# A change to a kernel

A Trainium2 kernel in raw Bass. Each change is traced through the code before it is run; then its result is given, and at the end why.

## The inputs

The reference program's inputs, by name, type and shape:

~~~text
x: float32 [16, 256, 256]
ctx_1024: float32 [16, 256, 256]
L0_xattn_gamma_media: float32 [256]
L0_xattn_beta_media: float32 [256]
L0_xattn_gamma_lat: float32 [256]
L0_xattn_beta_lat: float32 [256]
L0_xattn_Wq: float32 [256, 1024]
L0_xattn_bq: float32 [1024]
L0_xattn_Wkv: float32 [256, 2048]
L0_xattn_bkv: float32 [2048]
L0_xattn_Wo: float32 [1024, 256]
L0_xattn_bo: float32 [256]
L0_ffn_W1: float32 [1024, 256]
L0_ffn_b1: float32 [1024]
L0_ffn_W2: float32 [256, 1024]
L0_ffn_b2: float32 [256]
L0_ffn_scale: float32 []
L1_xattn_Wq_w: float32 [256, 256]
L1_xattn_Wq_b: float32 [256]
L1_xattn_Wk_w: float32 [256, 256]
L1_xattn_Wk_b: float32 [256]
L1_xattn_Wv_w: float32 [256, 256]
L1_xattn_Wv_b: float32 [256]
L1_ffn_Wg: float32 [8, 256, 256]
L1_ffn_Wu: float32 [8, 256, 256]
L1_ffn_Wd: float32 [8, 256, 256]
L1_ffn_Wr: float32 [256, 8]
L1_ffn_temperature: float32 [1]
~~~

## The kernel

This version passes the check below. Parts that the changes do not touch are left out, as marked.

~~~python
import concourse.bass as bass
from concourse import mybir
from contextlib import ExitStack
from dataclasses import dataclass
from typing import Any, Callable
F32 = mybir.dt.float32
F32R = mybir.dt.float32r
ACT = mybir.ActivationFunctionType
ALU = mybir.AluOpType
AX = mybir.AxisListType
P = 128
B = 16
S = 256
D = 256
ST = S // P
DC = D // P
# ... lines 17 to 64 left out
    def __init__(self, names, first, before=None, step=0, turn=None):
        self.names, self.first, self.before = names, first, before
# ... lines 67 to 78 left out
def latent_attention(nc, ctx, mem, x, ctx_in, x1, g_media, b_media, g_lat, b_lat, Wq, bq, Wkv, bkv, Wo, bo):
# ... lines 80 to 372 left out
    def vector(dve, other):
# ... lines 374 to 389 left out
        def norm_apply(b, k):
            src, dst = ((c_in, c_ln), (x_in, x_ln), (x_ln, x_ln2))[k]
            dve.wait_ge(rstd_ready, b * 3 + k + 1)
            for t in range(ST):
                last = nc.vector.tensor_scalar(dst[:, t, :], src[:, t, :], mv[:, k, t, 0:1],
                                               rstd[:, k, t:t + 1], ALU.subtract, ALU.mult)
            last.then_inc(ln_ready, 1)
# ... lines 397 to 412 left out
        norm_apply(0, 0)
        norm_apply(0, 1)
        norm_stats(0, 2)
        norm_apply(0, 2)
# ... lines 417 to 471 left out
        def turn(order, b, prev, nxt):
            i = 0
            for h in range(H):
# ... lines 475 to 480 left out
                if nxt:
                    if 1 <= h <= 3:
                        norm_apply(b + 1, h - 1)
# ... lines 484 to 632 left out
def ffn_attention_experts(nc, ctx, mem, first, x1, z, ctxT, out, W1T, b1, W2T, b2, scale, Wq, bq, Wk, bk, WvT, bv, Wg, Wu,
# ... lines 634 to 636 left out
    E = Wg.shape[0]
# ... lines 638 to 643 left out
    BANK = {("H", 0): 0, ("H", 1): 1, ("H", 2): 2, ("H", 3): 3, "Y0": 0, "Y1": 1, "V": 2, "B": 0,
            "Q": 1, "S": 3, "T": 0, "A": 2, "O": 1, "C": 3, "R": 0}
# ... lines 646 to 666 left out
    wr_two, wr_raw = put("low", "wr_two", [P, DC, 2, E], F32R), put("low", "wr_raw", [P, DC, E])
    index = put("low", "index", [P, E])
# ... lines 669 to 671 left out
    x3_s = put("low", "x3_s", [P, ST, D])
    ident, mhalf = first.ident, first.mhalf
    x1_s, ln = put("inputs", "x1_s", [P, ST, D]), put("inputs", "ln", [P, ST, D])
    xth, xtl = (put("inputs", n, [P, DC, S], F32R, odd=0) for n in ("xth", "xtl"))
# ... lines 676 to 691 left out
    bk_wide = xth[:].rearrange("p c (z m) -> p c z m", z=2)
# ... lines 693 to 696 left out
    sig, dist, near, wz, fb, top, mask, wts = (
        put("values0", n, [P, ST, E]) for n in ("sig", "dist", "near", "wz", "fb", "top", "mask", "wts"))
    top_at = put("values0", "top_at", [P, ST, E], mybir.dt.uint32)
# ... lines 700 to 703 left out
    for e in range(E):
# ... lines 705 to 718 left out
    expert_in = [sem(f"expert_in{e}") for e in range(E)]
# ... lines 720 to 741 left out
    gate_full, up_full, silu_done, he_ready, he_hi, he_lo, down_full, acc_ready = (
        sem(n) for n in ("gate_full", "up_full", "silu_done", "he_ready", "he_hi", "he_lo", "down_full", "acc_ready"))
# ... lines 744 to 782 left out
    def sync(sp):
# ... lines 784 to 817 left out
        def beside(h, done):
# ... lines 819 to 823 left out
            if done == "input":
# ... lines 825 to 834 left out
                sp.wait_ge(first.sems["sim_full"], B * E * ST)
# ... lines 836 to 843 left out
                for e in range(5, E):
                    experts_in(e)
        def rest():
            sp.sem_inc(out_done, 16)
            def turn(t, chain, more, more2, warm):
                if more2:
                    rows_load(t + 2)
                if more:
# ... lines 852 to 857 left out
                take(acc_ready, t * E + 2)
# ... lines 859 to 862 left out
    def gpsimd(pool):
# ... lines 864 to 894 left out
        def weight_low(n, w, q):
            take(w_hi[w], n * 4 + q + 1)
            raw, high, low = (w_piece(w, q, tile) for tile in W[w])
            nc.gpsimd.tensor_tensor(low, raw, f32(high), ALU.subtract).then_inc(w_lo[w], 1)
# ... lines 899 to 904 left out
        def early(h):
            if h == 4:
                for e in range(E):
# ... lines 908 to 913 left out
        def ahead(h):
# ... lines 915 to 932 left out
            if h == 7:
                weight_low(0, "1", 0)
                weight_low(0, "1", 1)
        def beside(h, done):
            if (h, done) == (0, "begin"):
                rstd_of(0, "A")
            if (h, done) == (0, "probs"):
                weight_low(0, "1", 2)
                weight_low(0, "1", 3)
            if (h, done) == (1, "probs"):
                for q in range(4):
                    weight_low(0, "2", q)
            if (h, done) == (2, "probs"):
                odd_scaled(1)
            if (h, done) == (3, "probs"):
# ... lines 948 to 951 left out
                nc.gpsimd.tensor_copy(wr[:, :, 0:2 * E].rearrange("p c (z e) -> p c z e", z=2), f32(wr_two[:]))\
# ... lines 953 to 972 left out
            if (h, done) == (7, "probs"):
                rstd_of(0, "C")
                for q in range(4):
                    weight_low(1, "1", q)
        def rest():
            def turn(t, chain, more, more2, warm):
                if more:
                    odd_scaled(t + 1)
                if warm:
# ... lines 982 to 984 left out
                if more:
# ... lines 986 to 988 left out
                if warm:
                    expert_low(5)
                if more:
# ... lines 992 to 995 left out
                if chain:
                    rstd_of(t, "C")
            sections_of(pool, turn)
        return Beside(early, ahead, beside, rest)
    def scalar(act):
# ... lines 1001 to 1033 left out
        def silu(i, e):
            act.wait_ge(gate_full, i * E + e + 1)
            nc.scalar.activation(act_e[:, e % 2, :], ps_g[:], ACT.Silu).then_inc(silu_done, 1)
        def hidden_high(i, e):
            act.wait_ge(he_ready, i * E + e + 1)
# ... lines 1039 to 1069 left out
        def c_high(t):
            act.wait_ge(up_full, t * E)
            copy_high(t, "C", xch[:])
# ... lines 1073 to 1095 left out
        def beside(h, done):
            if (h, done) == (0, ("V", 5)):
                act.wait_ge(w_ready, 4)
                copy_high(0, "A", xth[:])
# ... lines 1100 to 1117 left out
            if (h, done) == (4, ("O", 3)):
                copy_high(0, "B", xth[:])
# ... lines 1120 to 1125 left out
                softmax_exps(0)
            if (h, done) == (6, ("O", 5)):
                copy_high(0, "T", hh[:, PT, 0:S])
            if (h, done) == (6, ("T", 6, 1)):
                copy_high(1, "A", xth[:])
            if (h, done) == (7, ("O", 6)):
                rows_in_order(2)
                for q in range(4):
                    weight_high(1, "1", q)
            if (h, done) == (7, ("T", 7, 1)):
                for j in range(3):
                    expert_high(0, j)
            if (h, done) == (8, ("O", 7)):
                for q in range(4):
                    weight_high(1, "2", q)
                c_high(0)
                for j in range(3):
                    expert_high(1, j)
                r_copy(0)
                silu(0, 0)
                hidden_high(0, 0)
                tanh_high(0)
        def rest():
            def turn(t, chain, more, more2, warm):
                i = t - 1
                def experts(slot):
                    for e in warm_in(slot) if warm else ():
                        for j in range(3):
                            expert_high(e, j)
                experts(0)
                silu(i, 1)
                hidden_high(i, 1)
                if chain:
                    gelu_high(t, 0)
                    gelu_high(t, 1)
                if chain:
                    gelu_high(t, 2)
                    gelu_high(t, 3)
                routing_exps(i)
                experts(1)
                silu(i, 2)
                if chain:
                    context_high(t)
                hidden_high(i, 2)
                experts(2)
                if more:
                    for q in range(4):
                        update(t + 1, "1", q)
                silu(i, 3)
                hidden_high(i, 3)
                if chain:
                    copy_high(t, "V", hh[:, V, 0:S])
                experts(3)
                if more:
                    update(t + 1, "2", 0)
                if chain:
                    copy_high(t, "B", xth[:])
                if more:
                    update(t + 1, "2", 1)
                silu(i, 4)
                hidden_high(i, 4)
                if chain:
                    queries_high(t)
                experts(4)
                if more:
                    update(t + 1, "2", 2)
                    update(t + 1, "2", 3)
                silu(i, 5)
                if chain:
                    softmax_exps(t)
                hidden_high(i, 5)
                if more:
                    weight_high(t + 1, "1", 0)
                    weight_high(t + 1, "1", 1)
                if chain:
                    copy_high(t, "T", hh[:, PT, 0:S])
                silu(i, 6)
                hidden_high(i, 6)
                if more:
                    copy_high(t + 1, "A", xth[:])
# ... lines 1206 to 1211 stand in the diff
                if chain:
                    c_high(t)
                if more:
                    weight_high(t + 1, "2", 1)
                if chain:
                    r_copy(t)
                if more2:
                    rows_in_order(t + 2)
                if chain:
                    silu(t, 0)
                    hidden_high(t, 0)
                if more:
                    weight_high(t + 1, "2", 2)
                    weight_high(t + 1, "2", 3)
                if chain:
                    tanh_high(t)
            sections_of(act, turn)
        return Beside(early, ahead, beside, rest)
    def vector(dve):
        def take(s, value):
            dve.wait_ge(s, value)
            dve.sem_inc(took, 1)
        def norm_stats(n, w, src):
            for k in range(ST):
                last = nc.vector.bn_stats(stats[:, k, :], src[:, k, :])
            last.then_inc(stats_ready[w], 1)
            take(stats_ready[w], n + 1)
            for k in range(ST):
                last = nc.vector.bn_aggr(mv[:, k, :], stats[:, k, :])
            last.then_inc(var_ready[w], 1)
        def norm_apply(n, w, src):
            dve.wait_ge(rstd_ready[w], n + 1)
            for k in range(ST):
                last = nc.vector.tensor_scalar(ln[:, k, :], src[:, k, :], mv[:, k, 0:1], rstd[:, k:k + 1],
                                               ALU.subtract, ALU.mult)
            last.then_inc(ln_ready[w], 1)
        def rows_stats(n):
            dve.wait_ge(rows_in, n * 16 + 16)
            nc.vector.bn_stats(row_stats[:], first_rows[:]).then_inc(row_step, 1)
            take(row_step, n * 2 + 1)
            nc.vector.bn_aggr(row_mv[:], row_stats[:]).then_inc(row_step, 1)
        def rows_apply(n):
            dve.wait_ge(row_rstd_step, n * 2 + 2)
            nc.vector.tensor_scalar(first_rows[:], first_rows[:], row_mv[:, 0:1], row_rstd[:], ALU.subtract, ALU.mult)\
                .then_inc(rows_ready, 1)
        def weight_low(n, w, q):
            dve.wait_ge(w_hi[w], n * 4 + q + 1)
            raw, high, low = (w_piece(w, q, tile) for tile in W[w])
            nc.vector.tensor_tensor(low, raw, f32(high), ALU.subtract).then_inc(w_lo[w], 1)
        def attention_weight_low(name, done):
            dve.wait_ge(wqkv_hi, done)
            raw, high, low = once[name]
            nc.vector.tensor_tensor(low[:], raw[:], f32(high[:]), ALU.subtract).then_inc(wqkv_lo, 1)
        def folded_biases():
            dve.wait_ge(m_full, 1)
            nc.vector.tensor_scalar(v_b[:], OWN["UV"][:, 0:D], QSCALE, None, ALU.mult)
            nc.vector.tensor_reduce(sums[:], OWN["UV"][:, D:D + 6].rearrange("p (n z) -> p n z", z=2), AX.X, ALU.add)\
                .then_inc(uv_step, 1)
            dve.wait_ge(uv_step, 1)
            nc.vector.tensor_scalar(shift[:], sums[:, 0:1], QSCALE, None, ALU.mult)
            nc.vector.tensor_scalar(sums[:, 1:3], sums[:, 1:3], QSCALE, None, ALU.mult).then_inc(uv_step, 1)
        def folded_low():
            dve.wait_ge(wqkv_hi, 4)
            nc.vector.scalar_tensor_tensor(ml[:], halves(OWN["M"]), QSCALE, f32(mh[:]), ALU.mult, ALU.subtract)\
                .then_inc(wqkv_lo, 1)
        def expert_low(e, j):
            dve.wait_ge(warm_hi, 3 * e + j + 1)
            if e > 1:
                dve.wait_ge(warm_lo, 3 * e + j)
            raw, dh, dl = expert_piece(e, j)
            nc.vector.tensor_tensor(dl, raw, f32(dh), ALU.subtract).then_inc(warm_lo, 1)
        def context_low(t):
            dve.wait_ge(ct_hi, t + 1)
            raw = gel[0].rearrange("p (c s) -> p c s", c=DC) if isinstance(t, int) and t == 0 else ct_raw[:]
            nc.vector.tensor_tensor(ctl[:], raw, f32(cth[:]), ALU.subtract).then_inc(ct_lo, 1)
        def hidden(i, e):
            dve.wait_ge(silu_done, i * E + e + 1)
            dve.wait_ge(up_full, i * E + e + 1)
            nc.vector.tensor_tensor(act_e[:, e % 2, :], act_e[:, e % 2, :], ps_u[:], ALU.mult).then_inc(he_ready, 1)
        def hidden_low(i, e):
            dve.wait_ge(he_hi, i * E + e + 1)
            nc.vector.tensor_tensor(hel[:, e % 2].rearrange("p c s -> p (c s)"), act_e[:, e % 2, :],
                                    f32(heh[:, e % 2]).rearrange("p c s -> p (c s)"), ALU.subtract)\
                .then_inc(he_lo, 1)
        def weigh(i, e):
            dve.wait_ge(down_full, i * E + e + 1)
            if e == 0:
                dve.wait_ge(wts_ready, i + 1)
                dve.wait_ge(out_done, i * 16 + 16)
            else:
                dve.wait_ge(acc_ready, i * E + e + 2)
            for k in range(ST):
                last = nc.vector.scalar_tensor_tensor(acc[:, k, :], ps_d[e % 2][:, k * D:(k + 1) * D],
                                                      wts[:, k, e:e + 1], (x3_s if e == 0 else acc)[:, k, :],
                                                      ALU.mult, ALU.add)
            last.then_inc(acc_ready, 1)
# ... lines 1308 to 1311 left out
        def copy_low(n, name, dl, dh):
            dve.wait_ge(hi[name], n + 1)
            nc.vector.tensor_tensor(dl, halves(bank(n, name)), f32(dh), ALU.subtract).then_inc(lo[name], 1)
# ... lines 1315 to 1346 left out
            nc.vector.tensor_reduce(nmax[:], halves(bank(t, "S")), AX.X, ALU.max, negate=True)\
# ... lines 1348 to 1357 left out
        def third_residual(t):
# ... lines 1359 to 1362 left out
            for k in range(ST):
                last = nc.vector.scalar_tensor_tensor(x3_s[:, k, :], cd[:, k, :], rinv[:, k:k + 1], x2_s[:, k, :],
# ... lines 1365 to 1367 left out
        def scores_sum(t):
            dve.wait_ge(full["R"], 2 * t + 2)
            nc.vector.tensor_reduce(dist[:], ring[BANK["R"]][:, S:2 * S].rearrange("p (t m) -> p t m", t=ST)[:, :, 0:2 * E]
# ... lines 1371 to 1383 left out
        def routing(i, part):
            v = nc.vector
            tiles = range(ST)
            def wide(a):
                return a[:].unsqueeze(2).to_broadcast([P, ST, E])
# ... lines 1389 to 1443 left out
        def beside(h, done):
# ... lines 1445 to 1448 left out
            if (h, done) == (0, ("K", 2)):
                norm_apply(0, "A", x1_s)
            if (h, done) == (0, ("V", 5)):
                copy_low(0, "A", xtl[:], xth[:])
# ... lines 1453 to 1465 left out
                attention_weight_low("V", 3)
            if (h, done) == (4, "begin"):
                second_residual(0)
                norm_stats(0, "B", x2_s)
            if (h, done) == (4, ("K", 6)):
                norm_apply(0, "B", x2_s)
                folded_biases()
                folded_low()
                context_low(0)
            if (h, done) == (4, ("O", 3)):
                dve.wait_ge(x1_in, 32)
                norm_stats(1, "A", x1_s)
                copy_low(0, "B", xtl[:], xth[:])
                row_shifts(0)
            if (h, done) == (4, ("T", 4, 1)):
                norm_apply(1, "A", x1_s)
                copy_low(0, "V", hl[:, V, 0:S], hh[:, V, 0:S])
                bias_x2(0)
            if (h, done) == (5, "maxima"):
                queries_low(0)
            if (h, done) == (5, ("T", 5, 1)):
                maxima(0)
                rows_stats(2)
            if (h, done) == (6, "maxima"):
                inverses(0)
            if (h, done) == (6, ("O", 5)):
                copy_low(0, "T", hl[:, PT, 0:S], hh[:, PT, 0:S])
            if (h, done) == (6, ("T", 6, 1)):
                copy_low(1, "A", xtl[:], xth[:])
                rows_apply(2)
            if (h, done) == (7, ("T", 7, 1)):
                third_residual(0)
                norm_stats(0, "C", x3_s)
                for j in range(2):
                    expert_low(0, j)
            if (h, done) == (8, ("O", 7)):
                norm_apply(0, "C", x3_s)
                expert_low(0, 2)
            if (h, done) == (8, "residual"):
                copy_low(0, "C", xcl[:], xch[:])
                for j in range(3):
                    expert_low(1, j)
                hidden(0, 0)
                scores_sum(0)
                hidden_low(0, 0)
                distances(0)
                for q in range(4):
                    weight_low(1, "2", q)
        def rest():
            def turn(t, chain, more, more2, warm):
                i = t - 1
                hidden(i, 1)
                if chain and not warm:
                    weight_low(t, "2", 0)
                hidden_low(i, 1)
                if chain:
                    if not warm:
                        weight_low(t, "2", 1)
                        weight_low(t, "2", 2)
                        weight_low(t, "2", 3)
                    for n in range(HC // 2):
                        gelu_low(t, n)
                routing(i, 0)
                hidden(i, 2)
                routing(i, 1)
                if chain:
                    context_low(t)
                hidden_low(i, 2)
                routing(i, 2)
                if chain:
                    bias_x1(t)
                routing(i, 3)
                if chain:
                    second_residual(t)
                    norm_stats(t, "B", x2_s)
                weigh(i, 0)
                if chain:
                    norm_apply(t, "B", x2_s)
                hidden(i, 3)
                weigh(i, 1)
# ... lines 1546 to 1555 stand in the diff
                hidden(i, 4)
                if chain:
                    bias_x2(t)
                hidden_low(i, 4)
                if chain:
                    queries_low(t)
                weigh(i, 3)
                if more2:
                    rows_stats(t + 2)
                if more:
                    norm_apply(t + 1, "A", x1_s)
                if chain:
                    maxima(t)
                if warm:
                    for j in range(3):
                        expert_low(6, j)
                hidden(i, 5)
                hidden_low(i, 5)
                if chain:
                    inverses(t)
                weigh(i, 4)
                if chain:
                    copy_low(t, "T", hl[:, PT, 0:S], hh[:, PT, 0:S])
                if warm:
                    for j in range(3):
                        expert_low(7, j)
                if more and not warm:
                    weight_low(t + 1, "1", 0)
                hidden(i, 6)
                if chain:
                    third_residual(t)
# ... lines 1587 to 1603 stand in the diff
                weigh(i, 6)
                weigh(i, 7)
                if more:
                    weight_low(t + 1, "1", 2)
                if chain:
                    hidden(t, 0)
                    scores_sum(t)
                if more:
                    weight_low(t + 1, "1", 3)
                if chain:
                    hidden_low(t, 0)
                    distances(t)
            sections_of(dve, turn)
        return Beside(early, ahead, beside, rest)
    def tensor(pe):
        def product(out, parts, left_h, left_l, right_h, right_l):
            for n, part in enumerate(parts):
                lh, ll, rh, rl = left_h(part), left_l(part), right_h(part), right_l(part)
                nc.tensor.matmul(out, lh, rh, start=(n == 0), stop=False)
                nc.tensor.matmul(out, lh, rl, start=False, stop=False)
                last = nc.tensor.matmul(out, ll, rh, start=False, stop=(n == len(parts) - 1))
            return last
        def transposed(n, name):
            pe.wait_ge(ln_ready[name], n + 1)
            cd = halves(bank(n, name))
            for c in range(DC):
                for k in range(ST):
                    last = nc.tensor.transpose(cd[:, c, k * P:(k + 1) * P], ln[:, k, c * P:(c + 1) * P], ident[:])
            last.then_inc(full[name], 1)
        def h_fill(t, n):
            cd = halves(bank(t, ("H", n)))
            for k in range(2):
                cols = slice((2 * n + k) * P, (2 * n + k + 1) * P)
                last = product(cd[:, k, :], range(DC), lambda c: w1h[:, c, cols], lambda c: w1l[:, c, cols],
                               lambda c: xth[:, c, :], lambda c: xtl[:, c, :])
            last.then_inc(full["H", n], 1)
        def y_fill(t, k):
            q = slice(k * P, (k + 1) * P)
            product(bank(t, f"Y{k}")[:, 0:D], range(HC), lambda c: hh[:, c, q], lambda c: hl[:, c, q],
                    lambda c: w2_rows(w2h)[:, c, :], lambda c: w2_rows(w2l)[:, c, :]).then_inc(y_full, 1)
        def fold():
            v, sums_at = OWN["UV"][:, 0:D], OWN["UV"][:, D:D + 6]
            product(v, range(DC), lambda c: bk_wide[:, c, 0, :], lambda c: bk_wide[:, c, 1, :], lambda c: cth[:, c, :],
                    lambda c: ctl[:, c, :])
            for n in range(3):
                for c in range(DC):
                    for z, w in enumerate((mh, ml)):
                        st = bk_wide[:, c, z, :] if n == 0 else w[:, c, (n - 1) * P:n * P]
                        last = nc.tensor.matmul(sums_at[:, 2 * n:2 * n + 2], st, bqk[:, 0, c, :],
                                                start=(c == 0 and z == 0), stop=(c == DC - 1 and z == 1))
            last.then_inc(m_full, 1)
            cd = halves(OWN["M"])
            for k in range(DC):
                cols = slice(k * P, (k + 1) * P)
                last = product(cd[:, k, :], range(DC), lambda c: cth[:, c, cols], lambda c: ctl[:, c, cols],
                               lambda c: mh[:, c, :], lambda c: ml[:, c, :])
            last.then_inc(m_full, 1)
        def q_fill(t):
            cd = halves(bank(t, "Q"))
            for k in range(DC):
                cols = slice(k * P, (k + 1) * P)
                last = product(cd[:, k, :], range(DC), lambda c: mh[:, c, cols], lambda c: ml[:, c, cols],
                               lambda c: xth[:, c, :], lambda c: xtl[:, c, :])
            last.then_inc(full["Q"], 1)
        def v_fill(t):
            cd = halves(bank(t, "V"))
            for k in range(ST):
                q = slice(k * P, (k + 1) * P)
                last = product(cd[:, k, :], range(DC), lambda c: cth[:, c, q], lambda c: ctl[:, c, q],
                               lambda c: wvh[:, c, :], lambda c: wvl[:, c, :])
            last.then_inc(full["V"], 1)
        def s_fill(t):
            cd = halves(bank(t, "S"))
            for k in range(ST):
                q = slice(k * P, (k + 1) * P)
                last = product(cd[:, k, :], range(DC), lambda c: hh[:, Q.start + 2 * c, q], lambda c: hl[:, Q.start + 2 * c, q],
                               lambda c: cth[:, c, :], lambda c: ctl[:, c, :])
            last.then_inc(full["S"], 1)
        def t_fill(t):
            pe.wait_ge(hi["S"], t + 1)
# ... lines 1684 to 1714 left out
        def gate(i, e, opening=False):
            if not opening:
                pe.wait_ge(silu_done, i * E + e)
            into(ps_g, 0, e).then_inc(gate_full, 1)
        def up(i, e, opening=False):
            if not opening:
                pe.wait_ge(he_ready, i * E + e)
            into(ps_u, 1, e).then_inc(up_full, 1)
        def down(i, e):
            pe.wait_ge(he_lo, i * E + e + 1)
            pe.wait_ge(acc_ready, i * E + e + 1)
            for k in range(ST):
                q = slice(k * P, (k + 1) * P)
                last = product(ps_d[e % 2][:, k * D:(k + 1) * D], range(2), lambda c: heh[:, e % 2, c, q],
                               lambda c: hel[:, e % 2, c, q], lambda c: weh[e][:, 2, c, :],
                               lambda c: wel[e][:, 2, c, :])
            last.then_inc(down_full, 1)
# ... lines 1732 to 1735 left out
        def beside(h, done):
# ... lines 1737 to 1775 left out
                pe.wait_ge(lo["Q"], 1)
                s_fill(0)
            if (h, done) == (6, ("O", 5)):
                t_fill(0)
            if (h, done) == (6, ("T", 6, 1)):
                transposed(1, "A")
            if (h, done) == (7, ("O", 6)):
                o_fill(0)
            if (h, done) == (8, ("O", 7)):
                pe.wait_ge(lo["O"], 1)
            if (h, done) == (8, ("W", 0)):
                pe.wait_ge(first.sems["ring_lo"], first.fill_count(8, ("O", 7)))
                transposed(0, "C")
            if (h, done) == (8, ("W", 1)):
                pe.wait_ge(lo["C"], 1)
                pe.wait_ge(warm_lo, 3)
                pe.wait_ge(first.sems["exp_done"], B * E * ST)
                r_fill(0)
                gate(0, 0, opening=True)
                up(0, 0, opening=True)
                r_turned(0)
        def rest():
            pe.wait_ge(first.sems["x1_ready"], B)
            def turn(t, chain, more, more2, warm):
                i = t - 1
                def split(e):
                    if warm:
                        pe.wait_ge(warm_lo, 3 * e + 3)
                split(1)
                gate(i, 1)
                up(i, 1)
                if chain:
                    pe.wait_ge(lo["A"], t + 1)
                    pe.wait_ge(w_lo["1"], t * 4 + 4)
                    for n in range(HC // 2):
                        if n != 2:
                            pe.wait_ge({0: lo["R"], 1: lo["O"], 3: lo["C"]}[n], t)
                        h_fill(t, n)
                down(i, 0)
                split(2)
                gate(i, 2)
                up(i, 2)
                if chain:
                    for n in range(HC // 2):
                        pe.wait_ge(lo["H", n], t + 1)
                    pe.wait_ge(w_lo["2"], t * 4 + 4)
                    for k in range(ST):
                        y_fill(t, k)
                down(i, 1)
                split(3)
                gate(i, 3)
                up(i, 3)
                if chain:
                    pe.wait_ge(ct_lo, t + 1)
                    v_fill(t)
                down(i, 2)
                if chain:
                    pe.wait_ge(x2_ready, t + 1)
                    transposed(t, "B")
                split(4)
                gate(i, 4)
                up(i, 4)
                if chain:
                    pe.wait_ge(lo["B"], t + 1)
                    q_fill(t)
                down(i, 3)
                split(5)
                gate(i, 5)
                if chain:
                    pe.wait_ge(lo["Q"], t + 1)
                    s_fill(t)
                up(i, 5)
                down(i, 4)
                if chain:
                    t_fill(t)
                split(6)
                gate(i, 6)
                up(i, 6)
                if chain:
                    pe.wait_ge(lo["V"], t + 1)
# ... lines 1856 to 1865 stand in the diff
                down(i, 7)
                if chain:
                    pe.wait_ge(lo["C"], t + 1)
                    r_fill(t)
                    gate(t, 0)
                    up(t, 0)
                    r_turned(t)
            sections_of(pe, turn)
        return Beside(early, ahead, beside, rest)
    return {"sync": sync, "gpsimd": gpsimd, "scalar": scalar, "vector": vector, "tensor": tensor}
def program(nc, x, ctx_in, ctxT, a_args, b_args, out, x1, z):
    with ExitStack() as ctx:
        mem = Memory(nc)
        first = latent_attention(nc, ctx, mem, x, ctx_in, x1, *a_args)
        second = ffn_attention_experts(nc, ctx, mem, first, x1, z, ctxT, out, *b_args)
        block = ctx.enter_context(nc.Block())
        @block.sync
        def _(sp):
            other = second["sync"](sp)
            first.sync(sp, other)
            other.rest()
        @block.gpsimd
        def _(pool):
            other = second["gpsimd"](pool)
            first.gpsimd(pool, other)
            other.rest()
        @block.scalar
        def _(act):
            other = second["scalar"](act)
            first.scalar(act, other)
            other.rest()
        @block.vector
        def _(dve):
            other = second["vector"](dve)
            first.vector(dve, other)
            other.rest()
        @block.tensor
        def _(pe):
            other = second["tensor"](pe)
            first.tensor(pe, other)
            other.rest()
def kernel(x, ctx_1024, L0_xattn_gamma_media, L0_xattn_beta_media, L0_xattn_gamma_lat, L0_xattn_beta_lat, L0_xattn_Wq,
           L0_xattn_bq, L0_xattn_Wkv, L0_xattn_bkv, L0_xattn_Wo, L0_xattn_bo, L0_ffn_W1, L0_ffn_b1, L0_ffn_W2,
           L0_ffn_b2, L0_ffn_scale, L1_xattn_Wq_w, L1_xattn_Wq_b, L1_xattn_Wk_w, L1_xattn_Wk_b, L1_xattn_Wv_w,
           L1_xattn_Wv_b, L1_ffn_Wg, L1_ffn_Wu, L1_ffn_Wd, L1_ffn_Wr, L1_ffn_temperature):
    import numpy as np
    import concourse.bacc as bacc
    from concourse.bass_utils import run_bass_kernel_spmd
    def arr(a):
        return np.asarray(a)
    def cols(a):
        return arr(a).reshape(-1, P).T
    def row(a):
        return arr(a).reshape(1, -1)
    def padded(a):
        chunks = arr(a).reshape(-1, P, a.shape[1]).transpose(1, 0, 2)
        return np.pad(chunks, ((0, 0), (0, 0), (0, W2ROW - a.shape[1])))
    group_a = dict(
        g_media=cols(L0_xattn_gamma_media), b_media=cols(L0_xattn_beta_media), g_lat=cols(L0_xattn_gamma_lat),
        b_lat=cols(L0_xattn_beta_lat), Wq=arr(L0_xattn_Wq), bq=cols(L0_xattn_bq), Wkv=arr(L0_xattn_Wkv),
        bkv=arr(L0_xattn_bkv).reshape(2, -1, P).transpose(2, 0, 1), Wo=arr(L0_xattn_Wo), bo=row(L0_xattn_bo))
    group_b = dict(
        W1T=arr(L0_ffn_W1).T.reshape(-1, P, L0_ffn_W1.shape[0]).transpose(1, 0, 2), b1=cols(L0_ffn_b1), W2T=padded(arr(L0_ffn_W2).T), b2=row(L0_ffn_b2), scale=row(L0_ffn_scale),
        Wq1=arr(L1_xattn_Wq_w), bq1=cols(L1_xattn_Wq_b), Wk1=arr(L1_xattn_Wk_w), bk1=cols(L1_xattn_Wk_b),
        WvT=arr(L1_xattn_Wv_w).T, bv1=row(L1_xattn_Wv_b), Wg=arr(L1_ffn_Wg), Wu=arr(L1_ffn_Wu), Wd=arr(L1_ffn_Wd),
        Wr=arr(L1_ffn_Wr), temp=row(L1_ffn_temperature))
    tokens = dict(x=arr(x), ctx_in=arr(ctx_1024), ctxT=arr(ctx_1024).transpose(0, 2, 1))
    nc = bacc.Bacc("TRN2", target_bir_lowering=False, num_devices=1, dynamic_dma_scratch_size=1024)
    arrays, aps = {}, {}
    for name, a in {**tokens, **group_a, **group_b}.items():
        a = np.ascontiguousarray(a)
        arrays["in_" + name] = a
        aps[name] = nc.dram_tensor("in_" + name, a.shape, mybir.dt.from_np(a.dtype), kind="ExternalInput").ap()
    out = nc.dram_tensor("out_x", (B, S, D), F32, kind="ExternalOutput").ap()
    x1 = nc.dram_tensor("x1_between", (B, S, D), F32, kind="Internal").ap()
    z = nc.dram_tensor("rows_between", (B, 16, D), F32, kind="Internal").ap()
    program(nc, aps["x"], aps["ctx_in"], aps["ctxT"], [aps[n] for n in group_a], [aps[n] for n in group_b], out, x1, z)
    r = run_bass_kernel_spmd(nc, [arrays], core_ids=[0])
    return r.results[0]["out_x"]
~~~

## The check

Each version is built for the chip and then run in the instruction-level simulator with its race detector on. The run must end, and the outputs must be finite and agree with the reference within bounds. A version can fail by a data race, a semaphore race, a deadlock, NaN or inf, wrong values, a read of memory that it has not written, or a refusal by the build. The simulator fills memory that was never written with NaN and refuses most reads of bytes that still belong to an earlier tile.

## Change 1, to the kernel above

~~~diff
--- before.py
+++ after.py
@@ -1206,6 +1206,7 @@
                     weight_high(t + 1, "1", 2)
                     weight_high(t + 1, "1", 3)
                 silu(i, 7)
+                act.wait_ge(down_full, i * E + 6)
                 hidden_high(i, 7)
                 if more:
                     weight_high(t + 1, "2", 0)
@@ -1546,10 +1547,10 @@
                 hidden_low(i, 3)
                 if chain:
                     copy_low(t, "V", hl[:, V, 0:S], hh[:, V, 0:S])
+                weigh(i, 2)
+                if chain:
+                    copy_low(t, "B", xtl[:], xth[:])
                     row_shifts(t)
-                weigh(i, 2)
-                if chain:
-                    copy_low(t, "B", xtl[:], xth[:])
                 if more:
                     dve.wait_ge(x1_in, t * 16 + 32)
                     norm_stats(t + 1, "A", x1_s)
@@ -1587,17 +1588,18 @@
                     norm_stats(t, "C", x3_s)
                 if more:
                     copy_low(t + 1, "A", xtl[:], xth[:])
+                hidden_low(i, 6)
+                if chain:
+                    norm_apply(t, "C", x3_s)
+                hidden(i, 7)
                 weigh(i, 5)
-                if chain:
-                    norm_apply(t, "C", x3_s)
-                hidden_low(i, 6)
-                hidden(i, 7)
-                if more:
-                    weight_low(t + 1, "1", 0 if warm else 1)
                 hidden_low(i, 7)
+                if more and not warm:
+                    weight_low(t + 1, "1", 1)
                 if chain:
                     copy_low(t, "C", xcl[:], xch[:])
                 if more and warm:
+                    weight_low(t + 1, "1", 0)
                     weight_low(t + 1, "1", 1)
                 if more2:
                     rows_apply(t + 2)
@@ -1856,10 +1858,10 @@
                     o_fill(t)
                 if more:
                     transposed(t + 1, "A")
-                down(i, 5)
                 split(7)
                 gate(i, 7)
                 up(i, 7)
+                down(i, 5)
                 if chain:
                     transposed(t, "C")
                 down(i, 6)
~~~

### Trace

1. Hunks in order.
 - ACT: adds `act.wait_ge(down_full, i * E + 6)` before `hidden_high(i, 7)`; touches `heh[:, 1]`.
 - DVE: `row_shifts(t)` moves behind `weigh(i, 2)` and `copy_low(t, "B", ...)`.
 - DVE: `hidden_low(i, 6)`, `norm_apply(t, "C")` and `hidden(i, 7)` now precede `weigh(i, 5)`. The pieces of `weight_low(t + 1, "1", ...)` move; touches `hel`, `ln`, `act_e`, `ps_d[1]`, `w_lo`.
 - PE: `down(i, 5)` moves behind `gate(i, 7)` and `up(i, 7)`.

2. Can `hidden_high(i, 7)` overwrite `heh[:, 1]` while `down(i, 5)` still reads it? Before, up(i,7) followed down(i,5) on PE, so `he_ready` 8 covered this. Now it does not. `down` increments `down_full` once per expert. For i=0 the wait is 6, met by down(0,5), the sixth; for i=7 it is 62 = 56+6; for i=15 it is 126 = 120+6. Each value means exactly that down(i,5) has ended, and PE is the only incrementer printed. The new wait closes it.

3. `hel[:, 1]` has the same reader. `hidden_low(i, 7)` waits `he_hi` at i*E+8, which comes from the ACT instruction behind the new wait, so it inherits that order. Slot 0: hidden_high(i,6) needs `he_ready` i*E+7, hence up(i,6), which stands behind down(i,4) on PE; the Trainium skill's TensorE page says matmuls complete in program order.

4. A quieter loss: down(i,5) also waited `he_lo` i*E+6, before gate(i,7), which kept silu(i,7) off `act_e[:, 1]` until hidden_low(i,5) had read it. Is that gone? silu(i,7) follows hidden_high(i,6) on ACT, which waits `he_ready` i*E+7. That increment is hidden(i,6), which stands behind hidden_low(i,5) on DVE, a strict FIFO whose next op starts after the pipe empties. The WAR remains ordered by this second path.

5. PSUM. gate(i,7) still waits `silu_done` i*E+7 and up(i,7) `he_ready` i*E+7, so `ps_g` and `ps_u` are drained. down(i,5) writes `ps_d[1]` after `acc_ready` i*E+6. With two opening counts (weigh(1) waiting i*E+3 and the sync take at t*E+2 agree with that), this means weigh(i,3) has ended. down(i,7) needs i*E+8, meaning weigh(i,5). Both orders hold.

6. Does the new order close a cycle? PE reaches down(i,5) after up(i,7), which needs hidden(i,6) and silu(i,6). DVE then does hidden(i,7), needing gate 7 and up 7; weigh(i,5), needing down 5; hidden_low(i,7), needing ACT, needing down 5. down(i,6) needs hidden_low(i,6) and weigh(i,4), both earlier. down(i,7) needs hidden_low(i,7) and weigh(i,5), both earlier than weigh(i,6). `split(7)` needs `warm_lo` 24, given by expert_low(7, j) before hidden(i,6). No cycle shows. The Pool instructions before `rstd_of(t, "C")` are partly left out.

7. `norm_apply(t, "C")` writes `ln`; could transposed(t+1,"A") still be reading it? When `more` holds, copy_low(t+1,"A") precedes it on DVE and waits `hi["A"]`, which follows the transposes. On the last chain turn there is no such transpose, and the "B" transposes ended before q_fill's inputs existed. transposed(t,"C") needs this norm_apply, now earlier, and no later DVE step.

8. `xch`: c_high waits `up_full` t*E = i*E+8, that is, up(i,7) ended; `xcl` follows through `hi["C"]`. Reordering PE leaves this intact.

9. `w_lo["1"]`: not warm gives 0 (before hidden 6), 1, 2, 3; warm gives 0, 1 after copy_low "C", then 2, 3. Four increments per t+1 either way, under `more`, each with its own `w_hi` wait; h_fill waits t*4+4.

10. `row_shifts(t)`: its body is left out. The opening section already runs it right behind `copy_low(0, "B", ...)`, the new order. It still precedes bias_x2, queries_low, maxima and norm_apply(t+1,"A"). copy_low "B" needs only ACT's copy_high "B", and nothing printed there waits for row_shifts. No fault can be read from the printed lines.

11. Weighing: the riskiest access is hidden_high(i,7) onto `heh[:, 1]` beside down(i,5), closed by `act.wait_ge(down_full, i * E + 6)`. The `act_e` slot is closed by hidden_high(i,6)'s wait. The residual doubt is the body of row_shifts and the unseen Pool lines. The forecast is that it passes.

Verdict before the run: it passes the check (chance of passing: 83 in 100).

### Result

The version passed the check. It also gave the right result on a Trainium2 chip.

## Why change 1 passed

A near version failed with a data race:

~~~text
RaceCondition: Single-core race (core 0)
WRITE(b_heh_167) without proper synchronization with prior op READ(b_heh_167) which is PE instruction #7138, but this WRITE is only synchronized with PE instructions through #7136.
Prior Instruction I-7989 :  PE Matmult out=[dt.float32@ps_x_set:[[512, 128], [1, 256]]] in=[dt.float32r@b_wel5_185_set+1024:[[1536, 128], [1, 256]], dt.float32r@b_heh_167_set+512:[[1024, 128], [1, 128]]] start_tensor_calc=False stop_tensor_calc=False tile_size=(128, 128) tile_position=(0, 0) 
[cut]
~~~

From that version to this one:

~~~diff
--- before.py
+++ after.py
@@ -1207,4 +1207,5 @@
                     weight_high(t + 1, "1", 3)
                 silu(i, 7)
+                act.wait_ge(down_full, i * E + 6)
                 hidden_high(i, 7)
                 if more:
~~~

The place most likely to break is `hidden_high(i, 7)`, which writes `heh[:, 1]`, the slot that `down(i, 5)` reads, since 5 and 7 are both odd. In the starting kernel `down(i, 5)` stood ahead of `up(i, 7)` on PE, so the chain `up_full`, `hidden(i, 7)`, `he_ready` at i*E+8 told ACT that the read was over. The change puts `down(i, 5)` behind `up(i, 7)`, and that chain no longer covers it. The line that restores the order is `act.wait_ge(down_full, i * E + 6)`: `down` ends in `last.then_inc(down_full, 1)`, one per expert, so i*E+6 is reached only when `down(i, 5)` has ended.

The near version lacks only that line. Its message names the pair: a write of `b_heh_167` against PE instruction #7138, a Matmult reading `b_heh_167_set+512` together with `b_wel5_185_set`, expert 5's low weights. The write was synchronized with PE only through #7136. The rule is in the code and the message: a reused slot's writer on another engine must wait, directly or through a chain of waits, on an increment that shows the last read complete, such as one on the reading instruction or on a later compute instruction of its engine. `hidden_low(i, 7)` inherits the order for `hel[:, 1]` through `he_hi`.

The trace in hindsight. Step 2 decided it: it found the lost cover, counted `down_full` at 6, 62 and 126 correctly, and named the line that closes it. The near version's race confirms that the cover through `he_ready` was really gone.

One reason is loose. Step 4 rests the `act_e` order on "a strict FIFO whose next op starts after the pipe empties". The skill's VectorE page says a next op that is not held starts earlier, and that the DRAIN is no data-visibility fence. The read of `act_e[:, 1]` by `hidden_low(i, 5)` still precedes silu(i,7), with `hidden(i, 6)` between on the same queue; the passing run reported no race there.

Step 10 rested on the left-out body of `row_shifts`, and step 6 on left-out Pool lines; the pass settles both for the simulator.

To carry over. When a reader of a two-slot buffer is moved later on its engine, find which increment told the slot's next writer on another engine that the read was over, and check that a wait, direct or through a chain of waits, on an increment that shows the moved read complete, such as one on the read itself or on a later compute instruction of its engine, now stands before that write.
